# A change to a kernel

A Trainium2 kernel in raw Bass. Each change is traced through the code before it is run; then its result is given, and at the end why.

## The inputs

The reference program's inputs, by name, type and shape:

~~~text
x: float32 [3125, 256]
src: int32 [53125]
dst: int32 [53125]
L0_gnn_w: float32 [1]
L0_gnn_W1: float32 [64, 256]
L0_gnn_W2: float32 [32, 64]
L0_gnn_W3: float32 [256, 32]
L0_mix_Wq: float32 [256, 256]
L0_mix_Wkv: float32 [512, 256]
L0_mix_Wproj: float32 [256, 256]
L0_mix_bproj: float32 [256]
L0_ffn_router_w: float32 [8, 256]
L0_ffn_w1: float32 [8, 256, 256]
L0_ffn_b1: float32 [8, 256]
L0_ffn_w2: float32 [8, 256, 256]
L0_ffn_b2: float32 [8, 256]
~~~

## The kernel

This version passes the check below. Parts that the changes do not touch are left out, as marked.

~~~python
from contextlib import ExitStack
import concourse.bass as bass
import concourse.mybir as mybir
from concourse.alu_op_type import AluOpType as ALU
F32, F16, BF16 = mybir.dt.float32, mybir.dt.float16, mybir.dt.bfloat16
F32R = mybir.dt.float32r
I32, U32 = mybir.dt.int32, mybir.dt.uint32
ACT = mybir.ActivationFunctionType
AX_X = mybir.AxisListType.X
N, D = 3125, 256
NE = 53125
TP = 125
NT = N // TP
J = 5
G = NT // J
EC = NE // TP
P = 128
H1, H2 = 64, 32
NX = 8
HD = 32
NH = D // HD
# ... lines 22 to 28 stand in the diff
GT = TP // W
CODE = 16384
KW = 126
BLOCKS = [(0, 4), (4, 8), (8, 12), (12, 16), (16, 20), (20, 24), (24, 25)]
NBLK = len(BLOCKS)
HALF_TILES = 12
# ... lines 35 to 53 stand in the diff
        def sem(name):
            return ctx.enter_context(nc.semaphore(name))
        bank = [ctx.enter_context(nc.psum_tensor(f"bank{i}", [P, 512], F32)) for i in range(8)]
        agg = bank[0:3]
        lg_ps = bank[3]
# ... lines 59 to 65 left out
        xt_ps, hid_ps, y_ps = (y0, y1), (m0, m1), (h0, h1)
        class Region:
            def __init__(self, name, words):
                self.t, self.at, self.words = sb(name, [P, words]), 0, words
            def restart(self, at=0):
                self.at = at
                return self
            def take(self, rows, n, dt=F32):
                words = n if dt in (F32, I32) else (n + 1) // 2
                v = self.t[0:rows, self.at:self.at + words]
                self.at += words
                assert self.at <= self.words
                return v if dt == F32 else v.bitcast(dt)[:, 0:n]
        rows = sb("rows", [TP, NT, ROW])
        xb = rows[:, :, 0:D]
# ... lines 81 to 83 left out
        r.restart()
# ... lines 85 to 92 left out
        adjT_at = r.at
        adjT = r.take(P, 2 * NT * P, BF16).rearrange("p (s t n) -> p s t n", s=2, t=NT)
        r.restart(adjT_at)
# ... lines 96 to 101 left out
        assert r.at <= adjT_at + NT * P
        r.restart(adjT_at - 2 - NT * P // 2)
        eq = r.take(P, 4 * TP).rearrange("p (s n) -> p s n", s=2)
# ... lines 105 to 117 stand in the diff
        r.restart()
        spill_rows = r.take(TP, 3 * H1, BF16).rearrange("p (s h) -> p s h", s=3)
        spill_l = r.take(TP, TP, BF16)
        spill_t = r.take(TP, NT + 1, BF16)[:, 0:NT]
        spill_dst = r.take(TP, 1, I32)
        spill_rhs = r.take(TP, N + 1, BF16)[:, 0:N]
        WROW = 4 * D + 2
        r = Region("region_w", NX * WROW)
        src = r.take(TP, EC, I32)
# ... lines 127 to 133 left out
        r.restart()
        w_all = r.take(P, NX * WROW).rearrange("p (e f) -> p e f", e=NX)
        r = Region("region_c", 3 * WROW + 3 * D // 2 + 260)
        dst_rows = r.take(TP, NB * EC, I32).rearrange("p (b n) -> p b n", b=NB)
# ... lines 138 to 140 left out
        r.restart()
        wc = r.take(P, 3 * WROW).rearrange("p (s f) -> p s f", s=3)
        b2c = r.take(P, 3 * D, BF16).rearrange("p (s f) -> p s f", s=3)
        dst = sb("dst", [TP, EC], I32)
# ... lines 145 to 167 left out
        warm = sb("warm", [TP, 1])
        ones16 = sb("ones16", [P, P], BF16)
# ... lines 170 to 176 stand in the diff
        e_diff = sb("e_diff", [1, NX, NX])
        up_to = sb("up_to", [1, NX, NX])
        chunk_of = sb("chunk_of", [1, MC])
        chunk_row = sb("chunk_row", [1, MC])
        list_row = sb("list_row", [1, 2, NX + 1])
# ... lines 182 to 190 left out
        row_i = sb("row_i", [TP, NB], I32)
        start_f = sb("start_f", [TP, NB])
        start_i = sb("start_i", [TP, NB], I32)
        held = sb("held", [TP, 1])
        unheld = sb("unheld", [P, 1])
        spill = sb("spill", [P, 1], I32)
# ... lines 197 to 207 left out
        mv2 = sb("mv2", [TP, 2, J, 2])
        std2 = sb("std2", [TP, 2, J])
# ... lines 210 to 215 left out
        ex = sb("ex", [TP, J])
        exs = sb("exs", [TP, J])
        oh = sb("oh", [TP, J, 2, NX], BF16)
        ohs = sb("ohs", [TP, 2, NX])
# ... lines 220 to 226 stand in the diff
        expert_f = sb("expert_f", [1, 2, MC])
        prior = sb("prior", [1, 2, MC])
        first_row = sb("first_row", [1, 2, MC])
        expert_i = sb("expert_i", [1, 2 * MC], I32)
        row_of = sb("row_of", [1, 2 * MC], I32)
        edges_in, z_in, gnn_in, q_in, kv_in, mix_in, ffn_in = map(sem, (
            "edges_in", "z_in", "gnn_in", "q_in", "kv_in", "mix_in", "ffn_in"))
        x_in = [sem(f"x_in{g}") for g in range(G)]
        pool_set, pool_step, iotas_set, eps_set, dve_step, act_step = map(sem, (
            "pool_set", "pool_step", "iotas_set", "eps_set", "dve_step", "act_step"))
        stats_done, std_done, shift_done, xn_done, xn_added, bp_added = map(sem, (
            "stats_done", "std_done", "shift_done", "xn_done", "xn_added", "bp_added"))
        t1_ready, t1_copied, zk_ready, z_copied, q_read, qv_ready, k_read, v_read = map(sem, (
            "t1_ready", "t1_copied", "zk_ready", "z_copied", "q_read", "qv_ready", "k_read", "v_read"))
        k_done, qp_done, ctx_used, ctx_ready, ctx_masked, ctx_turned, ctx_back, mout_ready, mout_done = map(sem, (
            "k_done", "qp_done", "ctx_used", "ctx_ready", "ctx_masked", "ctx_turned", "ctx_back", "mout_ready", "mout_done"))
        zstep, zparts_done, ztab_stored = map(sem, ("zstep", "zparts_done", "ztab_stored"))
        codes_done, codes_stored, diag_done, first_ready, row_done, rows_landed, start_done = map(sem, (
            "codes_done", "codes_stored", "diag_done", "first_ready", "row_done", "rows_landed", "start_done"))
        wins_landed = [sem(f"wins_landed{b}") for b in range(NB)]
        rows_in = [sem(f"rows_in{b}") for b in range(NB)]
        value_done, held_done, held_ready, turned, keys_done, spill_known = map(sem, (
            "value_done", "held_done", "held_ready", "turned", "keys_done", "spill_known"))
        pad_zeroed, wident_done, koh_done, loh_done, chunk_ready, adj_done = map(sem, (
            "pad_zeroed", "wident_done", "koh_done", "loh_done", "chunk_ready", "adj_done"))
        turned_in = [sem(f"turned_in{s}") for s in range(2)]
        summed, agg_ready = map(sem, ("summed", "agg_ready"))
        den_ready, den_inv, widened, den_spread, qn_done, mix_ready, mix_added = map(sem, (
            "den_ready", "den_inv", "widened", "den_spread", "qn_done", "mix_ready", "mix_added"))
        spill_copied, spill_landed, spill_step, spill_ready, spill_summed = map(sem, (
            "spill_copied", "spill_landed", "spill_step", "spill_ready", "spill_summed"))
        h1_done, g2_ready, h2_act, h2_dve = map(sem, ("h1_done", "g2_ready", "h2_act", "h2_dve"))
        w_in, b2_in, b2_step, b2_done, rows_set, null_set, nulls_stored = map(sem, (
            "w_in", "b2_in", "b2_step", "b2_done", "rows_set", "null_set", "nulls_stored"))
        g3_ready, x2_done, stats2_done, var2_done, std2_done, shift2_done, tk_done = map(sem, (
            "g3_ready", "x2_done", "stats2_done", "var2_done", "std2_done", "shift2_done", "tk_done"))
        t3_ready, tkT_done, lg_ready, lg_read, diff_done, ex_done, oh_done, pos_ready, pos_read = map(sem, (
# ... lines 264 to 272 stand in the diff
        def column(tile):
            return (tile % HALF_TILES) * TP if tile < 2 * HALF_TILES else HALF_TILES * TP
# ... lines 275 to 283 left out
        def h2_at(lo, hi, step=1):
            return h2T.rearrange("p (s n) -> p s n", n=TP)[:, lo:hi:step, :]
        def ps_at(ps, lo, hi, step=1):
            return ps[:, 0:4 * TP].rearrange("p (s n) -> p s n", n=TP)[:, lo:hi:step, :]
        def block_out(i):
            if i == NBLK - 1:
                return lg_ps[0:H1, 0:TP]
# ... lines 291 to 294 left out
        def _(sp):
            def load_x(g):
                tiles = a["x"].rearrange("(g t p) d -> g p t d", p=TP, g=G)[g]
                sp.dma_start(xb[0:112, g * J:(g + 1) * J, :], tiles[0:112]).then_inc(x_in[g], 16)
                sp.dma_start(xb[112:TP, g * J:(g + 1) * J, :], tiles[112:TP]).then_inc(x_in[g], 16)
            for g in range(3):
                load_x(g)
            sp.dma_start(src, a["src"].rearrange("(p c) -> p c", p=TP)).then_inc(edges_in, 16)
            sp.dma_start(dst[:], a["dst"].rearrange("(p c) -> p c", p=TP)).then_inc(edges_in, 16)
            for g in range(3, G):
                load_x(g)
            sp.dma_start(wself[:], a["w"].rearrange("(a b) -> a b", a=1).to_broadcast([TP, 1])).then_inc(gnn_in, 16)
            sp.dma_start(w2g[0:H1, :], a["W2T"]).then_inc(gnn_in, 16)
            sp.dma_start(w2g[H1:2 * H1, :], a["W2T"]).then_inc(gnn_in, 16)
            for q in range(3):
                sp.dma_start(w3g[q * H2:(q + 1) * H2, :], a["W3T"]).then_inc(gnn_in, 16)
            sp.dma_start(b2own[:], a["b2"].rearrange("e (q f) -> (e q) f", f=NX * D // P)).then_inc(b2_in, 16)
            sp.dma_start(bp[:], a["bp"].rearrange("(a d) -> a d", a=1).to_broadcast([TP, D])).then_inc(mix_in, 16)
            sp.dma_start(wp[:], a["WpT"].rearrange("(k p) h -> p k h", p=P)).then_inc(mix_in, 16)
            sp.wait_ge(codes_done, 1)
# ... lines 315 to 323 stand in the diff
            for k in range(2):
                for at, name in ((k * D, "w1"), ((2 + k) * D, "w2")):
                    sp.dma_start(w_all[:, :, at:at + D], a[name].rearrange("e (k p) f -> k p e f", p=P)[k]
                                 ).then_inc(w_in, 16)
            sp.dma_start(w_all[:, :, 4 * D:WROW], a["b1T"].rearrange("p (e k) -> p e k", e=NX)).then_inc(w_in, 16)
            sp.wait_ge(b2_step, 5)
            sp.wait_ge(rows_set, 3)
            for s in range(3):
                sp.dma_start(b2all[s:s + 1, :, :].rearrange("a e d -> a (e d)"), b2part[:, s, :]).then_inc(b2_done, 16)
            def store_z(g):
                tiles = slice(g * J, (g + 1) * J)
                sp.wait_ge(zparts_done, g + 1)
                sp.dma_start(ztab.rearrange("(t p) h -> p t h", p=TP)[:, tiles, :],
# ... lines 337 to 339 left out
            sp.wait_ge(xn_done, NT)
            sp.wait_ge(ctx_used, NT)
            for t in range(NT):
                sp.wait_ge(adj_done, NBLK * (t + 1))
                if t >= 2:
                    sp.wait_ge(summed, t - 1)
                sp.dma_start_transpose(adjT[:, t % 2, :, :], adj[:, t % 2, :, :]).then_inc(turned_in[t % 2], 16)
                if t == 0:
# ... lines 348 to 369 stand in the diff
            nc.gpsimd.memset(ident[:], 0.0).then_inc(pool_step, 1)
            nc.gpsimd.memset(same_head[:], 1.0).then_inc(pool_step, 1)
            nc.gpsimd.memset(ones[:], 1.0)
            nc.gpsimd.memset(zeros[:], 0.0)
            nc.gpsimd.memset(ones16[:], 1.0)
            for s in range(2):
# ... lines 376 to 381 stand in the diff
            pool.wait_ge(pool_step, 2)
            nc.gpsimd.affine_select(out=ident[:], in_=ident[:], compare_op=ALU.not_equal, fill=1.0, base=0,
                                    pattern=[[-1, P]], channel_multiplier=1).then_inc(pool_set, 1)
            nc.gpsimd.iota(group_of[:], [[TP, NB]], base=0, channel_multiplier=1,
                           allow_small_or_imprecise_dtypes=True)
            nc.gpsimd.iota(group_dst[:], [[TP * W, NB]], base=0, channel_multiplier=W,
                           allow_small_or_imprecise_dtypes=True)
            nc.gpsimd.iota(iota16[:], [[1, P]], base=0, channel_multiplier=0,
                           allow_small_or_imprecise_dtypes=True)
            nc.gpsimd.iota(iota_x[:], [[0, J], [1, NX]], base=0, channel_multiplier=0,
                           allow_small_or_imprecise_dtypes=True).then_inc(iotas_set, 1)
            blocks = same_head[:].rearrange("p (b c) -> p b c", c=HD)
            nc.gpsimd.affine_select(out=blocks, in_=blocks, compare_op=ALU.is_ge, fill=0.0, base=0,
                                    pattern=[[-HD, P // HD], [0, HD]], channel_multiplier=1).then_inc(pool_step, 1)
            pool.wait_ge(pool_step, 3)
            nc.gpsimd.affine_select(out=blocks, in_=blocks, compare_op=ALU.is_ge, fill=0.0, base=HD - 1,
                                    pattern=[[HD, P // HD], [0, HD]], channel_multiplier=-1)
# ... lines 399 to 401 left out
            def set_tables():
                pool.wait_ge(rows_set, 3)
                nc.gpsimd.affine_select(out=before[:], in_=before[:], compare_op=ALU.is_gt, fill=0.0, base=0,
# ... lines 405 to 417 stand in the diff
                pool.wait_ge(rows_set, 4)
                nc.gpsimd.tensor_copy(rows[:, :, D], token_of[:]).then_inc(rows_set, 1)
            def keep(t):
                pool.wait_ge(xn_done, t + 1)
                nc.gpsimd.tensor_scalar(xb[:, t, :], xb[:, t, :], rstd1[:, t:t + 1], shift[:, t:t + 1], ALU.mult,
# ... lines 423 to 434 left out
            for t in range(NT):
                keep(t)
                if t == 10:
                    pool.wait_ge(row_done, 1)
                    for b in range(NB):
                        nc.gpsimd.indirect_dma_start(
                            dst_rows[:, b, :], None, a["dst"].rearrange("(p c) -> p c", p=TP),
                            bass.IndirectOffsetOnAxis(row_i[:, b:b + 1], 0)).then_inc(rows_in[b], 16)
                if t == 15:
                    pool.wait_ge(start_done, 1)
                    pool.wait_ge(codes_stored, 16)
                    for b in range(NB):
                        nc.gpsimd.indirect_dma_start(
                            win[:, b, :], None, codes,
                            bass.IndirectOffsetOnAxis(start_i[:, b:b + 1], 0)).then_inc(wins_landed[b], 16)
# ... lines 450 to 464 left out
            for t in range(NT):
# ... lines 466 to 469 left out
                nc.gpsimd.tensor_copy(wide[:, t % 2, :].rearrange("p (h a) -> p h a", a=HD),
                                      heads.to_broadcast([TP, NH, HD])).then_inc(widened, 1)
# ... lines 472 to 477 left out
            with pool.If(pool.value_load(spill[0:1, 0:1], min_val=0, max_val=1) > 0):
                pool.wait_ge(summed, NT)
                pool.sem_inc(spill_summed, 1)
                with pool.Fori(0, EC) as c:
                    pool.wait_ge(spill_summed, c + 1)
                    nc.gpsimd.tensor_copy(spill_dst, dst[:, bass.ds(c, 1)]).then_inc(spill_copied, 1)
                    pool.wait_ge(spill_copied, c + 1)
                    pool.sem_inc(passed, 1)
                    nc.gpsimd.indirect_dma_start(
                        spill_rows.rearrange("p s h -> p (s h)"), None, ztab,
                        bass.IndirectOffsetOnAxis(spill_dst, 0)).then_inc(spill_landed, 16)
                pool.wait_ge(spill_summed, EC + 1)
# ... lines 490 to 521 stand in the diff
            act.dma_start(wzkv[:, :, H1:H1 + 2 * D], a["WkvT"].rearrange("(k p) h -> p k h", p=P)).then_inc(kv_in, 16)
            act.dma_start(wq[:], a["WqT"].rearrange("(k p) h -> p k h", p=P)).then_inc(q_in, 16)
            act.wait_ge(eps_set, 1)
            nc.scalar.activation(warm[:], epsc[:], ACT.Sqrt)
            act.wait_ge(stats_done, 1)
            nc.scalar.activation(std[:, 0:J], mv[:, 0:J, 1], ACT.Sqrt, bias=epsc[:]).then_inc(std_done, 1)
# ... lines 528 to 551 left out
            for t in range(NT):
                if t in (1, 5):
                    lo, hi = (J, 3 * J) if t == 1 else (3 * J, NT)
                    act.wait_ge(stats_done, 2 if t == 1 else 3)
                    nc.scalar.activation(std[:, lo:hi], mv[:, lo:hi, 1], ACT.Sqrt, bias=epsc[:]).then_inc(std_done, 1)
# ... lines 557 to 559 left out
            def store_chunks(n):
# ... lines 561 to 568 left out
                to = adj[:, t % 2, :, 0:TP].rearrange("p t (c u) -> p c t u", u=W)[:, lo:hi, :, :]
# ... lines 570 to 596 left out
            def normalize_tokens(g):
                lo, hi = ROUT[g]
                act.wait_ge(shift2_done, g + 1)
                for j in range(hi - lo):
                    nc.scalar.activation(xb[:, lo + j, :], x2[:, g % 3, j, :], ACT.Identity,
                                         scale=rstd2[:, g % 2, j:j + 1], bias=shift2[:, g % 2, j:j + 1]).then_inc(tk_done, 1)
# ... lines 603 to 617 left out
            for g in range(NR):
                n = ROUT[g][1] - ROUT[g][0]
                if g + 1 < NR:
                    normalize_tokens(g + 1)
                act.wait_ge(diff_done, g + 1)
                nc.scalar.activation(ex[:, 0:n], ex[:, 0:n], ACT.Exp).then_inc(ex_done, 1)
                if g + 1 < NR:
                    copy_tokens(g + 1)
                if g + 2 < NR:
                    token_scale(g + 2)
            def copy_x(c):
                act.wait_ge(xt_ready, c + 1)
                if c >= 2:
                    act.wait_ge(hid_ready, c - 1)
                nc.scalar.copy(xT[:, c % 2, :], xt_ps[c % 2][:, 0:D]).then_inc(xT_done, 1)
            def gelu(c):
                act.wait_ge(hid_ready, c + 1)
                act.wait_ge(w_copied, c + 1)
                if c >= 2:
                    act.wait_ge(y_ready, c - 1)
                for f in range(2):
                    last = nc.scalar.activation(hT[:, c % 2, f * P:(f + 1) * P], hid_ps[c % 2][:, f * P:(f + 1) * P],
                                                ACT.Gelu, bias=wc[:, c % 3, 4 * D + f:4 * D + f + 1])
# ... lines 641 to 648 stand in the diff
                    copy_x(c + 1)
                gelu(c)
                if c < MC:
                    act.wait_ge(xch_in[c % XB], (c // XB + 1) * 16)
                    restore(c)
        @block.vector
        def _(dve):
            step = [0]
            def link(ins):
                step[0] += 1
# ... lines 659 to 669 left out
            def shifts(t0, t1, n):
                dve.wait_ge(std_done, n)
                link(nc.vector.reciprocal(rstd[:, t0:t1], std[:, t0:t1]))
                nc.vector.tensor_scalar(rstd1[:, t0:t1], rstd[:, t0:t1], 1.0, None, ALU.add)
                nc.vector.scalar_tensor_tensor(shift[:, t0:t1], mv[:, t0:t1, 0], -1.0, rstd[:, t0:t1], ALU.mult,
                                               ALU.mult).then_inc(shift_done, 1)
                dve.wait_ge(shift_done, n)
            def normalize(t):
                if t >= 2:
                    dve.wait_ge(t1_ready, t - 1)
                nc.vector.tensor_scalar(xn[:, t % 2, :], xb[:, t, :], rstd[:, t:t + 1], shift[:, t:t + 1],
                                        ALU.mult, ALU.add).then_inc(xn_done, 1)
# ... lines 682 to 701 left out
            def finish_codes():
# ... lines 703 to 705 left out
                nc.vector.tensor_scalar(diag, ident[0:TP, 0:TP], gid[:, 0:1], None, ALU.mult).then_inc(diag_done, 1)
# ... lines 707 to 842 left out
            def invert(t):
# ... lines 844 to 851 left out
                nc.vector.reciprocal(den[:, 1, heads], den[:, 0, heads]).then_inc(den_inv, 1)
            def divide(t):
# ... lines 854 to 856 left out
                nc.vector.tensor_tensor(qn[:, t % 2, :], spread_ps[:, 0:CB], qp_all[:, t, :],
                                        ALU.mult).then_inc(qn_done, 1)
# ... lines 859 to 891 left out
            def relu(to, got):
                return nc.vector.tensor_scalar(to, got, 0.0, None, ALU.max)
# ... lines 894 to 899 left out
            def chain(ins):
                link(ins)
            def add_graph(g):
# ... lines 903 to 915 left out
                for j in range(hi - lo):
                    last = nc.vector.bn_aggr(mv2[:, g % 2, j, :], stats2[:, g % 2, j, :])
                last.then_inc(var2_done, 1)
            def scale(g):
                lo, hi = ROUT[g]
                n = hi - lo
# ... lines 922 to 929 stand in the diff
            def choose(g):
                n = ROUT[g][1] - ROUT[g][0]
                dve.wait_ge(lg_ready, g + 1)
                nc.vector.tensor_copy(lg[:, 0:n, :].rearrange("p j x -> p (j x)"), lg_ps[0:TP, 0:n * NX]
# ... lines 934 to 937 left out
                chain(last)
                for j in range(n):
                    nc.vector.max_index(top_at[:, j, :], top[:, j, :], lg[:, j, :])
                nc.vector.tensor_tensor(ex[:, 0:n], top[:, 0:n, 1], top[:, 0:n, 0], ALU.subtract).then_inc(diff_done, 1)
                dve.wait_ge(diff_done, g + 1)
                chain(nc.vector.tensor_copy(top_atf[:, 0:n, :], top_at[:, 0:n, 0:2]))
                if g >= 1:
                    dve.wait_ge(pos_ready, g)
                for r2 in range(2):
                    last = nc.vector.tensor_tensor(oh[:, 0:n, r2, :], iota_x[:, 0:n, :],
                                                   top_atf[:, 0:n, r2:r2 + 1].to_broadcast([TP, n, NX]), ALU.is_equal)
                last.then_inc(oh_done, 1)
            def weigh(g):
                lo, hi = ROUT[g]
# ... lines 952 to 959 stand in the diff
                                        flat, ALU.add).then_inc(pos_read, 1)
                dve.wait_ge(pos_read, g + 1)
                chain(nc.vector.tensor_tensor(place[:, 0:n, :], place[:, 0:n, :],
# ... lines 963 to 969 stand in the diff
                                            ).then_inc(cum_done, 1)
            nc.vector.memset(cum[:], 0.0).then_inc(cum_done, 1)
# ... lines 972 to 974 left out
            scale(0)
            add_graph(1)
            for g in range(NR):
                if g + 1 < NR:
                    scale(g + 1)
                choose(g)
                if g + 2 < NR:
# ... lines 982 to 985 left out
            counts = lg_ps[0:1, 0:2 * NX].rearrange("p (r x) -> p r x", r=2)
            chain(nc.vector.tensor_copy(held_of[:], counts))
            nc.vector.tensor_tensor(list_row[:, :, 0:NX], held_of[:], base[0:1, :].rearrange("p (r x) -> p r x", r=2),
                                    ALU.add)
            chain(nc.vector.tensor_scalar(nch[:], held_of[:], 1.0 / P, (P - 1.0) / P - 0.5 + 0.25 / P, ALU.mult, ALU.add))
            chain(nc.vector.tensor_scalar(nch[:], nch[:], MAGIC, -MAGIC, ALU.add, ALU.add))
            for r2 in range(2):
                last = nc.vector.tensor_tensor(upto[:, r2, :, :], up_to[:], nch[:, r2:r2 + 1, :].to_broadcast([1, NX, NX]),
                                               ALU.mult)
            chain(last)
            chain(nc.vector.tensor_reduce(ends[:], upto[:], AX_X, ALU.add))
            for r2 in range(2):
                last = nc.vector.tensor_tensor(past[:, r2, :, :], ends[:, r2:r2 + 1, :].to_broadcast([1, MC, NX]),
                                               chunk_of[:].rearrange("p (c a) -> p c a", a=1).to_broadcast([1, MC, NX]),
                                               ALU.is_le)
            chain(last)
            chain(nc.vector.tensor_reduce(expert_f[:], past[:], AX_X, ALU.add))
            chain(nc.vector.scalar_tensor_tensor(list_row[:, :, 0:NX], ends[:], -float(P), list_row[:, :, 0:NX],
                                                 ALU.mult, ALU.add))
            chain(nc.vector.tensor_tensor(to_next[:], list_row[:, :, 1:NX + 1], list_row[:, :, 0:NX], ALU.subtract))
            for r2 in range(2):
                last = nc.vector.tensor_tensor(past[:, r2, :, :], past[:, r2, :, :],
                                               to_next[:, r2:r2 + 1, :].to_broadcast([1, MC, NX]), ALU.mult)
            chain(last)
            chain(nc.vector.tensor_reduce(prior[:], past[:], AX_X, ALU.add))
            for r2 in range(2):
                last = nc.vector.scalar_tensor_tensor(first_row[:, r2, :], prior[:, r2, :], list_row[:, r2, 0:1],
                                                      chunk_row[:], ALU.add, ALU.add)
            chain(last)
            nc.vector.tensor_copy(row_of[:], first_row[:].rearrange("p r c -> p (r c)"))
# ... lines 1016 to 1020 left out
            def copy_weights(c):
                e = dve.value_load(expert_i[0:1, c:c + 1], min_val=0, max_val=NX - 1)
                if c >= 3:
                    dve.wait_ge(y_ready, c - 2)
                nc.vector.tensor_copy(wc[:, c % 3, :].rearrange("p (a f) -> p a f", a=1), w_all[:, bass.ds(e, 1), :])
                nc.vector.tensor_copy(b2c[:, c % 3, :].rearrange("p (a f) -> p a f", a=1), b2all[:, bass.ds(e, 1), :]
                                      ).then_inc(w_copied, 1)
# ... lines 1028 to 1044 stand in the diff
                if c + 2 < NCH:
                    copy_weights(c + 2)
                dve.wait_ge(xch_in[c % XB], (c // XB + 1) * 16)
                weigh_rows(c)
        @block.tensor
        def _(pe):
# ... lines 1051 to 1054 left out
            def keep_clock(ps, n):
                for _ in range(n):
                    nc.tensor.matmul(ps[:], ones16[:], zeros[:], start=True, stop=True)
# ... lines 1058 to 1129 left out
            zero(lg_ps[:, CTX0:CTX0 + nctx], False).then_inc(ctx_ready, 1)
# ... lines 1131 to 1142 left out
            def add_up(t, i):
# ... lines 1144 to 1151 left out
                if i == 3:
                    first, end = rows_of(t)
                    to = agg[(t % HALF_TILES) // 4][first:end, (t % 4) * TP:(t % 4 + 1) * TP] if t < NT - 1 else \
# ... lines 1155 to 1227 left out
            zero(lg_ps[:, 0:TP], False).then_inc(agg_ready, 1)
# ... lines 1229 to 1232 left out
            def graph2(ps, tiles, first):
                for t in tiles:
                    half, end = rows_of(t)
                    q, at = quad_of(t)
                    to = 2 if t == NT - 1 else at - first
# ... lines 1238 to 1244 left out
            def graph3(g):
                lo, hi = ROUT[g]
                pe.wait_ge(h2_act, 1 if g < 3 else 2)
                if g >= 2:
                    pe.wait_ge(h2_dve, 1 if g < NR - 1 else 2)
                if g >= 1:
                    pe.wait_ge(x2_done, lo)
                for t in range(lo, hi):
                    q, at = quad_of(t)
# ... lines 1254 to 1314 left out
            pe.wait_ge(lg_read, NR)
            nc.tensor.matmul(lg_ps[0:1, 0:2 * NX], ones16[0:TP, 0:1], cum[:], start=True, stop=False)
            for j in range(ROUT[-1][1] - ROUT[-1][0]):
                last = nc.tensor.matmul(lg_ps[0:1, 0:2 * NX], ones16[0:TP, 0:1], oh[:, j, :, :].rearrange("p r x -> p (r x)"),
                                        start=False, stop=(j == ROUT[-1][1] - ROUT[-1][0] - 1))
            last.then_inc(cnt_ready, 1)
            def turn_rows(c):
                pe.wait_ge(xch_in[c % XB], (c // XB + 1) * 16)
                if c >= 2:
                    pe.wait_ge(xT_done, c - 1)
                for k in range(2):
                    last = nc.tensor.transpose(xt_ps[c % 2][:, k * P:(k + 1) * P], xch[:, c % XB, k * P:(k + 1) * P],
                                               ident[:])
                last.then_inc(xt_ready, 1)
            def first_layer(c):
                pe.wait_ge(xT_done, c + 1)
                pe.wait_ge(w_copied, c + 1)
                if c >= 2:
                    pe.wait_ge(gelu_done, c - 1)
                for f in range(2):
                    for k in range(2):
                        last = nc.tensor.matmul(hid_ps[c % 2][:, f * P:(f + 1) * P],
                                                wc[:, c % 3, k * D + f * P:k * D + (f + 1) * P],
                                                xT[:, c % 2, k * P:(k + 1) * P], start=(k == 0), stop=(k == 1))
                last.then_inc(hid_ready, 1)
            def second_layer(c):
                pe.wait_ge(gelu_done, c + 1)
                if c >= 2:
                    pe.wait_ge(ys_done, c - 1)
                nc.tensor.matmul(y_ps[c % 2][:, 0:D], ones16[:], b2c[:, c % 3, :], start=True, stop=False)
                for f in range(2):
                    last = nc.tensor.matmul(y_ps[c % 2][:, 0:D], hT[:, c % 2, f * P:(f + 1) * P],
                                            wc[:, c % 3, (2 + f) * D:(3 + f) * D], start=False, stop=(f == 1))
                last.then_inc(y_ready, 1)
            pe.wait_ge(pos_read, NR)
            pe.wait_ge(x2_done, NT)
            pe.wait_ge(tkT_done, copies_to(NR))
            pe.wait_ge(table_done, 1)
            keep_clock(m0, 20)
            turn_rows(0)
            turn_rows(1)
            first_layer(0)
            for c in range(NCH):
                if c + 2 < NCH:
                    turn_rows(c + 2)
                if c + 1 < NCH:
                    first_layer(c + 1)
                second_layer(c)
def kernel(**inputs):
    import numpy as np
    import concourse.bacc as bacc
    from concourse.bass_utils import run_bass_kernel_spmd
    g = {k: np.asarray(v) for k, v in inputs.items()}
# ... lines 1368 to 1377 left out
    a = {k: nc.dram_tensor(f"in_{k}", v.shape, mybir.dt.from_np(v.dtype), kind="ExternalInput").ap()
         for k, v in arrays.items()}
    out = nc.dram_tensor("out", (N, D), F32, kind="ExternalOutput").ap()
# ... lines 1381 to 1383 left out
~~~

## The check

Each version is built for the chip and then run in the instruction-level simulator with its race detector on. The run must end, and the outputs must be finite and agree with the reference within bounds. A version can fail by a data race, a semaphore race, a deadlock, NaN or inf, wrong values, a read of memory that it has not written, or a refusal by the build. The simulator fills memory that was never written with NaN and refuses most reads of bytes that still belong to an earlier tile. The race detector takes semaphore waits and drains, with what follows from them, as order. Queue order serves between TensorE's matmuls and transposes, except in the row-tile case below; on another engine it does not order a compute instruction's write after an earlier compute instruction's read, whatever the distance. It also counts as data races, when nothing orders them, two engines on one PSUM bank and 32-partition quadrant, reads included; two matmuls from different row tiles of one tiling mode into one bank and quadrant; and two Pool instructions in which different Q7 cores both read or both write the same 16 partitions, the cores being counted from each operand's start partition. A wait on an engine's compute instruction covers its earlier compute instructions. Most reads of SBUF or PSUM bytes last written under another tensor's name are refused, padding included.

## Change 1, to the kernel above

~~~diff
--- before.py
+++ after.py
@@ -22,7 +22,9 @@
 EPS = 1e-5
 MAGIC = 12582912.0
 CB = 2 * TP
-ROW = D + 5
+ROW = D + 6
+PART, WIDE = ROW, ROW + D
+TOKEN, NEXT, W_A, W_B, SPAN, MEAN = range(D, D + 6)
 W = 5
 NG = N // W
 NB = NG // TP
@@ -35,19 +37,19 @@
 MC = 32
 ROUT = [(0, 2), (2, 7), (7, 12), (12, 17), (17, 22), (22, 25)]
 NR = len(ROUT)
-BETWEEN, EARLY = 1, 13
-XB = 6
+XB = 8
 NCH = 2 * MC
 CAP = P + N + 3
 NULLS = MC - -(-N // P)
 RR = NX * CAP + NULLS * P
-NOWHERE = 4096.0
+NOWHERE = 65536.0
 CTX0 = 128
 assert NG == NB * TP and GT * W == TP and NE % TP == 0
 def build(nc, a, out):
     ztab = nc.dram_tensor("ztab", (N, 3 * H1), BF16, kind="Internal").ap()
     codes = nc.dram_tensor("codes", (NE, 1), F32, kind="Internal").ap()
-    xs = nc.dram_tensor("xs", (2 * RR, ROW), F32, kind="Internal").ap()
+    xs = nc.dram_tensor("xs", (RR, ROW), F32, kind="Internal").ap()
+    xs_next = nc.dram_tensor("xs_next", (RR, WIDE), F32, kind="Internal").ap()
     with ExitStack() as ctx:
         def sb(name, shape, dt=F32):
             return ctx.enter_context(nc.sbuf_tensor(name, shape, dt))
@@ -105,13 +107,13 @@
         rq = r.take(P, 4 * TP).rearrange("p (s n) -> p s n", s=2)
         assert r.at <= adjT_at - 2
         r.restart()
+        xch = r.take(P, XB * WIDE).rearrange("p (s d) -> p s d", s=XB)
+        r.restart()
         h1T = r.take(P, (HALF_TILES + 1) * TP)
         x2 = r.take(TP, 3 * J * D).rearrange("p (s j d) -> p s j d", s=3, j=J)
         tkT = r.take(P, 4 * J * TP).rearrange("p (s k n) -> p s k n", s=2, k=2)
         xT = r.take(P, 2 * D).rearrange("p (s d) -> p s d", s=2)
         hT = r.take(P, 2 * D).rearrange("p (s d) -> p s d", s=2)
-        ys = r.take(P, 4 * D).rearrange("p (s d) -> p s d", s=4)
-        xch = r.take(P, XB * ROW).rearrange("p (s d) -> p s d", s=XB)
         to_row = r.take(P, NCH, I32)
         past = r.take(1, 2 * MC * NX).rearrange("p (r c x) -> p r c x", r=2, c=MC)
         upto = r.take(1, 2 * NX * NX).rearrange("p (r x y) -> p r x y", r=2, x=NX)
@@ -170,7 +172,7 @@
         before = sb("before", [TP, TP], BF16)
         token_of = sb("token_of", [TP, NT])
         base = sb("base", [TP, 2 * NX])
-        null = sb("null", [P, ROW])
+        null = sb("null", [P, WIDE])
         b2own = sb("b2own", [P, NX * D // P])
         b2left = sb("b2left", [P, NX * D // P])
         b2part = sb("b2part", [P, 3, NX * D // P], BF16)
@@ -220,7 +222,7 @@
         cum = sb("cum", [TP, 2 * NX], BF16)
         place = sb("place", [TP, J, 2 * NX])
         slot_f = sb("slot_f", [TP, J, 2])
-        slot_i = sb("slot_i", [TP, NT, 2], I32)
+        slot_i = sb("slot_i", [TP, NT, 1], I32)
         held_of = sb("held_of", [1, 2, NX])
         nch = sb("nch", [1, 2, NX])
         ends = sb("ends", [1, 2, NX])
@@ -264,9 +266,9 @@
             "t3_ready", "tkT_done", "lg_ready", "lg_read", "diff_done", "ex_done", "oh_done", "pos_ready", "pos_read"))
         slot_done, cum_done, cnt_ready, table_done = map(sem, (
             "slot_done", "cum_done", "cnt_ready", "table_done"))
-        sent = [sem(f"sent{r2}") for r2 in range(2)]
+        sent = sem("sent")
         xch_in = [sem(f"xch_in{s}") for s in range(XB)]
-        added = [sem(f"added{s}") for s in range(4)]
+        added = [sem(f"added{s}") for s in range(XB)]
         xt_ready, xT_done, w_copied, hid_ready, gelu_done, y_ready, ys_done = map(sem, (
             "xt_ready", "xT_done", "w_copied", "hid_ready", "gelu_done", "y_ready", "ys_done"))
         passed, restored, below_done = sem("passed"), sem("restored"), sem("below_done")
@@ -315,9 +317,9 @@
             sp.dma_start(codes.rearrange("(p c) a -> p (c a)", p=TP), code).then_inc(codes_stored, 16)
             sp.dma_start(rw[:], a["rT"].rearrange("(k p) h -> p k h", p=P)).then_inc(ffn_in, 16)
             sp.wait_ge(null_set, 1)
-            for r2 in range(2):
-                sp.dma_start(xs[r2 * RR + NX * CAP:(r2 + 1) * RR, :].rearrange("(b p) d -> p b d", p=P),
-                             null[:].rearrange("p (a d) -> p a d", a=1).to_broadcast([P, NULLS, ROW])
+            for to, w in ((xs, ROW), (xs_next, WIDE)):
+                sp.dma_start(to[NX * CAP:RR, :].rearrange("(b p) d -> p b d", p=P),
+                             null[:, 0:w].rearrange("p (a d) -> p a d", a=1).to_broadcast([P, NULLS, w])
                              ).then_inc(nulls_stored, 16)
             sp.wait_ge(keys_done, 2)
             sp.wait_ge(codes_stored, 16)
@@ -348,22 +350,26 @@
                     store_z(G - 1)
                 if 2 <= t < 2 + 2 * NX:
                     r2, e = divmod(t - 2, NX)
-                    at = r2 * RR + e * CAP
-                    sp.dma_start(xs[at:at + P, :], null[:]).then_inc(nulls_stored, 16)
+                    to, w = ((xs, ROW), (xs_next, WIDE))[r2]
+                    sp.dma_start(to[e * CAP:e * CAP + P, :], null[:, 0:w]).then_inc(nulls_stored, 16)
             def load_chunk(c):
-                at = sp.value_load(row_of[0:1, c:c + 1], min_val=0, max_val=2 * RR - P)
+                at = sp.value_load(row_of[0:1, c:c + 1], min_val=0, max_val=RR - P)
                 if c >= XB:
-                    sp.wait_ge(ys_done, c - XB + 1)
-                sp.dma_start(xch[:, c % XB, :], xs[bass.ds(at, P), :]).then_inc(xch_in[c % XB], 16)
+                    sp.wait_ge(added[c % XB], c // XB * 16)
+                if c < MC:
+                    sp.dma_start(xch[:, c % XB, 0:ROW], xs[bass.ds(at, P), :]).then_inc(xch_in[c % XB], 16)
+                else:
+                    sp.dma_start(xch[:, c % XB, :], xs_next[bass.ds(at, P), :]).then_inc(xch_in[c % XB], 16)
             sp.wait_ge(table_done, 1)
             sp.wait_ge(nulls_stored, (2 + 2 * NX) * 16)
-            sp.wait_ge(sent[0], NT * 16)
+            sp.wait_ge(sent, NT * 16)
             for c in range(NCH):
                 if c == MC:
-                    sp.wait_ge(sent[1], NT * 16)
+                    for s in range(XB):
+                        sp.wait_ge(added[s], len(range(s, MC, XB)) * 16)
                 load_chunk(c)
-            for s in range(4):
-                sp.wait_ge(added[s], NCH // 4 * 16)
+            for s in range(XB):
+                sp.wait_ge(added[s], len(range(s, NCH, XB)) * 16)
         @block.gpsimd
         def _(pool):
             nc.gpsimd.memset(epsc[:], EPS).then_inc(eps_set, 1)
@@ -376,6 +382,7 @@
                 nc.gpsimd.memset(vb[:, s, :, P:P + 1], 1.0)
             nc.gpsimd.memset(before[:], 1.0).then_inc(rows_set, 1)
             nc.gpsimd.memset(null[:, 0:D], 0.0)
+            nc.gpsimd.memset(null[:, ROW:WIDE], 0.0)
             nc.gpsimd.memset(null[:, D:ROW], NOWHERE).then_inc(null_set, 1)
             nc.gpsimd.memset(b2all[:], 0.0).then_inc(rows_set, 1)
             nc.gpsimd.memset(rows[:, :, D:ROW], 0.0).then_inc(rows_set, 1)
@@ -405,13 +412,13 @@
                                         pattern=[[1, TP]], channel_multiplier=-1)
                 nc.gpsimd.iota(token_of[:], [[TP, NT]], base=0, channel_multiplier=1,
                                allow_small_or_imprecise_dtypes=True).then_inc(rows_set, 1)
-                nc.gpsimd.iota(base[:], [[RR, 2], [CAP, NX]], base=P, channel_multiplier=0,
+                nc.gpsimd.iota(base[:], [[0, 2], [CAP, NX]], base=P, channel_multiplier=0,
                                allow_small_or_imprecise_dtypes=True)
                 nc.gpsimd.iota(e_diff[:], [[1, NX], [-1, NX]], base=0, channel_multiplier=0,
                                allow_small_or_imprecise_dtypes=True)
                 nc.gpsimd.iota(chunk_of[:], [[1, MC]], base=0, channel_multiplier=0,
                                allow_small_or_imprecise_dtypes=True)
-                nc.gpsimd.iota(list_row[:, :, NX], [[RR, 2]], base=NX * CAP + NULLS * P - MC * P, channel_multiplier=0,
+                nc.gpsimd.iota(list_row[:, :, NX], [[0, 2]], base=NX * CAP + NULLS * P - MC * P, channel_multiplier=0,
                                allow_small_or_imprecise_dtypes=True)
                 nc.gpsimd.iota(chunk_row[:], [[P, MC]], base=0, channel_multiplier=0,
                                allow_small_or_imprecise_dtypes=True).then_inc(rows_set, 1)
@@ -490,32 +497,28 @@
             for b in range(NB):
                 pool.wait_ge(rows_in[b], 16)
                 pool.wait_ge(wins_landed[b], 16)
-            def send(t, r2):
-                nc.gpsimd.indirect_dma_start(xs, bass.IndirectOffsetOnAxis(slot_i[:, t, r2:r2 + 1], 0),
-                                             rows[:, t, :], None).then_inc(sent[r2], 16)
+            def send(t):
+                nc.gpsimd.indirect_dma_start(xs, bass.IndirectOffsetOnAxis(slot_i[:, t, 0:1], 0),
+                                             rows[:, t, :], None).then_inc(sent, 16)
             for g, (lo, hi) in enumerate(ROUT):
                 pool.wait_ge(tk_done, hi)
                 pool.wait_ge(slot_done, g + 1)
                 for t in range(lo, hi):
-                    send(t, 0)
-                for t in range(g * BETWEEN, (g + 1) * BETWEEN if g < NR - 1 else EARLY):
-                    send(t, 1)
-            def add_rows(c):
+                    send(t)
+            def hand_on(c):
                 pool.wait_ge(ys_done, c + 1)
-                to = bass.IndirectOffsetOnAxis(to_row[:, c:c + 1], 0)
-                if c < MC:
-                    nc.gpsimd.indirect_dma_start(out, to, ys[:, c % 4, :], None, bounds_check=N - 1, oob_is_err=False
-                                                 ).then_inc(added[c % 4], 16)
-                else:
-                    nc.gpsimd.indirect_dma_start(out, to, ys[:, c % 4, :], None, bounds_check=N - 1, oob_is_err=False,
-                                                 compute_op=ALU.add).then_inc(added[c % 4], 16)
-            for c in range(NCH):
-                if c == MC:
-                    for s in range(4):
-                        pool.wait_ge(added[s], MC // 4 * 16)
-                add_rows(c)
-                if c % 2 == 0 and c // 2 + EARLY < NT:
-                    send(c // 2 + EARLY, 1)
+                nc.gpsimd.indirect_dma_start(xs_next, bass.IndirectOffsetOnAxis(to_row[:, c:c + 1], 0),
+                                             xch[:, c % XB, :], None, bounds_check=RR - 1, oob_is_err=False
+                                             ).then_inc(added[c % XB], 16)
+            def write_rows(c):
+                pool.wait_ge(ys_done, c + 1)
+                nc.gpsimd.indirect_dma_start(out, bass.IndirectOffsetOnAxis(to_row[:, c:c + 1], 0),
+                                             xch[:, c % XB, PART:WIDE], None, bounds_check=N - 1, oob_is_err=False
+                                             ).then_inc(added[c % XB], 16)
+            for c in range(MC):
+                hand_on(c)
+            for c in range(MC, NCH):
+                write_rows(c)
         @block.scalar
         def _(act):
             act.dma_start(wzkv[:, :, 0:H1], a["W1T"].rearrange("(k p) h -> p k h", p=P)).then_inc(z_in, 16)
@@ -641,8 +644,8 @@
                 last.then_inc(gelu_done, 1)
             def restore(c):
                 s = c % XB
-                nc.scalar.activation(xch[:, s, 0:D], xch[:, s, 0:D], ACT.Identity, scale=xch[:, s, D + 3:D + 4],
-                                     bias=xch[:, s, D + 4:D + 5]).then_inc(restored, 1)
+                nc.scalar.activation(xch[:, s, PART:WIDE], xch[:, s, 0:D], ACT.Identity,
+                                     scale=xch[:, s, SPAN:SPAN + 1], bias=xch[:, s, MEAN:MEAN + 1]).then_inc(restored, 1)
             copy_x(0)
             for c in range(NCH):
                 if c + 1 < NCH:
@@ -922,8 +925,8 @@
                 dve.wait_ge(std2_done, g + 1)
                 if g >= 2:
                     dve.wait_ge(tk_done, ROUT[g - 2][1])
-                nc.vector.tensor_scalar(rows[0:TP, lo:hi, D + 3], std2[:, g % 2, 0:n], 1.0, None, ALU.add)
-                nc.vector.tensor_copy(rows[0:TP, lo:hi, D + 4], mv2[:, g % 2, 0:n, 0])
+                nc.vector.tensor_scalar(rows[0:TP, lo:hi, SPAN], std2[:, g % 2, 0:n], 1.0, None, ALU.add)
+                nc.vector.tensor_copy(rows[0:TP, lo:hi, MEAN], mv2[:, g % 2, 0:n, 0])
                 chain(nc.vector.reciprocal(rstd2[:, g % 2, 0:n], std2[:, g % 2, 0:n]))
                 nc.vector.scalar_tensor_tensor(shift2[:, g % 2, 0:n], mv2[:, g % 2, 0:n, 0], -1.0, rstd2[:, g % 2, 0:n],
                                                ALU.mult, ALU.mult).then_inc(shift2_done, 1)
@@ -952,8 +955,8 @@
                 n = hi - lo
                 dve.wait_ge(ex_done, g + 1)
                 chain(nc.vector.tensor_scalar(exs[:, 0:n], ex[:, 0:n], 1.0, None, ALU.add))
-                chain(nc.vector.reciprocal(rows[0:TP, lo:hi, D + 1], exs[:, 0:n]))
-                chain(nc.vector.tensor_tensor(rows[0:TP, lo:hi, D + 2], rows[0:TP, lo:hi, D + 1], ex[:, 0:n], ALU.mult))
+                chain(nc.vector.reciprocal(rows[0:TP, lo:hi, W_A], exs[:, 0:n]))
+                chain(nc.vector.tensor_tensor(rows[0:TP, lo:hi, W_B], rows[0:TP, lo:hi, W_A], ex[:, 0:n], ALU.mult))
                 dve.wait_ge(pos_ready, g + 1)
                 flat = base[:].rearrange("p (a n) -> p a n", a=1).to_broadcast([TP, n, 2 * NX])
                 nc.vector.tensor_tensor(place[:, 0:n, :], pos_ps[0:TP, 0:n * 2 * NX].rearrange("p (j n) -> p j n", j=n),
@@ -963,7 +966,8 @@
                                               oh[:, 0:n].rearrange("p j r x -> p j (r x)"), ALU.mult))
                 chain(nc.vector.tensor_reduce(slot_f[:, 0:n, :], place[:, 0:n, :].rearrange("p j (r x) -> p j r x", r=2),
                                               AX_X, ALU.add))
-                nc.vector.tensor_copy(slot_i[0:TP, lo:hi, :], slot_f[:, 0:n, :]).then_inc(slot_done, 1)
+                nc.vector.tensor_copy(rows[0:TP, lo:hi, NEXT], slot_f[:, 0:n, 1])
+                nc.vector.tensor_copy(slot_i[0:TP, lo:hi, :], slot_f[:, 0:n, 0:1]).then_inc(slot_done, 1)
                 if g + 1 < NR:
                     chain(nc.vector.tensor_reduce(ohs[:], oh[:, 0:n].rearrange("p j r x -> p r x j"), AX_X, ALU.add))
                     nc.vector.tensor_tensor(cum[:], cum[:], ohs[:].rearrange("p r x -> p (r x)"), ALU.add
@@ -1028,17 +1032,12 @@
             def weigh_rows(c):
                 s = c % XB
                 dve.wait_ge(y_ready, c + 1)
+                goal, weight = (NEXT, W_A) if c < MC else (TOKEN, W_B)
+                nc.vector.tensor_copy(to_row[:, c:c + 1], xch[:, s, goal:goal + 1])
                 if c < MC:
                     dve.wait_ge(restored, c + 1)
-                if c >= 4:
-                    dve.wait_ge(added[c % 4], c // 4 * 16)
-                nc.vector.tensor_copy(to_row[:, c:c + 1], xch[:, s, D:D + 1])
-                if c < MC:
-                    nc.vector.scalar_tensor_tensor(ys[:, c % 4, :], y_ps[c % 2][:, 0:D], xch[:, s, D + 1:D + 2],
-                                                   xch[:, s, 0:D], ALU.mult, ALU.add).then_inc(ys_done, 1)
-                else:
-                    nc.vector.tensor_scalar(ys[:, c % 4, :], y_ps[c % 2][:, 0:D], xch[:, s, D + 2:D + 3], None,
-                                            ALU.mult).then_inc(ys_done, 1)
+                nc.vector.scalar_tensor_tensor(xch[:, s, PART:WIDE], y_ps[c % 2][:, 0:D], xch[:, s, weight:weight + 1],
+                                               xch[:, s, PART:WIDE], ALU.mult, ALU.add).then_inc(ys_done, 1)
             copy_weights(0)
             copy_weights(1)
             for c in range(NCH):
~~~

### Trace

1. The hunks, in order.
   - Constants: ROW goes from 261 to 262, WIDE = 518, PART = 262. TOKEN..MEAN are columns 256..261.
   - BETWEEN and EARLY go, XB is 8, NOWHERE is 65536. MC stays 32 and NCH 64.
   - DRAM: `xs` becomes (RR, 262), and `xs_next` (RR, 518) is new.
   - `xch` moves to the start of its region, under `h1T` and `x2`; `ys` goes.
   - `null` widens to 518, and `slot_i` becomes [TP, NT, 1].
   - `sent` is one semaphore, and `added` has eight.
   - SP: null stores go to both tables. `load_chunk` waits on `added`. The c == MC wait changes, and so do the tail waits.
   - Pool: one new memset, `base` and `list_row` iotas with step 0, sends only for choice 0, then `hand_on` and `write_rows`.
   - ACT: `restore` writes PART:WIDE.
   - DVE: `scale` and `weigh` use the column names, NEXT is stored, and `weigh_rows` adds in place into `xch`.

2. Is NOWHERE outside both bounds? NULLS = 32 - 25 = 7, so RR = 8 * 3256 + 896 = 26944. `hand_on` has `bounds_check=RR - 1` = 26943 and `write_rows` has N - 1 = 3124. 65536 exceeds both, is exact in fp32 and fits int32. Null rows are dropped in both phases.

3. Is `null` written in full before it is stored? Columns 0:256 and 262:518 get 0.0, and 256:262 gets NOWHERE with `.then_inc(null_set, 1)` on the last memset; a wait on that covers the two earlier ones. SP waits `null_set` >= 1. The stores are 2 + 16 = 18, and SP waits `(2 + 2 * NX) * 16` = 288, the full total. The counts agree.

4. Does the moved `xch` overwrite live data? It takes 8 * 518 = 4144 words. `h1T` takes 13 * 125 = 1625 words and `x2` runs from 1625 to 5465, so `xch` overlies both but stops short of `tkT`. The first load follows `sp.wait_ge(sent, NT * 16)`. The sends follow `pool.wait_ge(tk_done, hi)` up to 25, and `tk_done` is incremented by the ACT instruction that reads `x2`. That ACT work in turn waits `shift2_done`, which follows the DVE statistics of `x2`. `h1T` feeds the graph layers that produce `x2`. The views share one region tensor, so the name does not change. The overlay is ordered.

5. NEXT and the sends. `nc.vector.tensor_copy(rows[0:TP, lo:hi, NEXT], slot_f[:, 0:n, 1])` comes just before the `slot_i` copy that increments `slot_done`, so the Pool wait on `slot_done` covers both. `slot_f` was ordered by `chain`. Its next overwrite follows later `chain` waits, which cover both reads. With base step 0 the slots stay below 26944, exact in fp32. `sent` reaches 25 * 16 = 400, and only that total is awaited.

6. Row starts: `list_row[:, :, NX]` = 26048 + 896 - 4096. Chunk 25, the earliest unused one, starts at 26048, and chunk 31 starts at 26816 = RR - P. The new `max_val=RR - P` fits. Chunk reads stay inside written lists and null blocks.

7. One slot through phase 1. Load 0 fills `xch[:, 0, 0:ROW]`. PE turns it, and `restore(0)` writes PART:WIDE from columns 0:256 with SPAN and MEAN. DVE waits `restored` >= 1 and then adds y * W_A in place, incrementing `ys_done`. `hand_on(0)` reads all 518 columns after `ys_done` >= 1. Every column has a writer. Load 8 waits `added[0]` >= 16, that is `hand_on(0)` landed, which follows all the readers of slot 0. `to_row[:, c]` is copied before the instruction that increments `ys_done`. No race shows here.

8. The boundary c == MC is next. SP now runs, before load 32:
   `for s in range(XB): sp.wait_ge(added[s], len(range(s, MC, XB)) * 16)`.
   Each length is 4, so every `added[s]` must reach 64. For s = 6 that means chunks 6, 14, 22 and 30; for s = 7 it means 7, 15, 23 and 31. So load 32 is not issued until `hand_on(30)` and `hand_on(31)` have landed. Question: does any engine need load 32 before it produces chunks 30 and 31?

9. PE's printed loop is unchanged:
   `if c + 2 < NCH: turn_rows(c + 2)`, then `first_layer(c + 1)`, then `second_layer(c)`.
   - Trip c = 0 turns chunk 2, whose load is free (2 < 8).
   - Trip c = 6 turns chunk 8, whose load needs `added[0]` >= 16, from chunk 0. `second_layer(0)` ran six trips earlier, so it moves.
   - Trip c = 29 turns chunk 31, whose load needs `added[7]` >= 48, through chunk 23. It moves, and `second_layer(29)` follows.
   - Trip c = 30 begins with `turn_rows(32)`, whose first line is `pe.wait_ge(xch_in[c % XB], (c // XB + 1) * 16)`: `xch_in[0]` >= 80. Loads 0, 8, 16 and 24 give 64. The missing 16 come from load 32 alone.

10. Following the chain from that wait: load 32 waits `added[6]` >= 64. The last 16 come from `hand_on(30)`, which waits `ys_done` >= 31. That increment is made by `weigh_rows(30)` after `dve.wait_ge(y_ready, c + 1)`, here `y_ready` >= 31. `y_ready` number 31 comes from `second_layer(30)`, which sits on the PE queue after `turn_rows(32)` in the same trip. PE takes its waits in order, and the reorder the Trainium skill's TensorE page describes only pulls weight loads ahead of matmuls; matmuls stay in program order. So `second_layer(30)` cannot run, and the cycle closes: PE waits on SP, SP on Pool, Pool on DVE, DVE on PE.

11. Could another increment break the cycle? `xch_in[0]` is incremented only by `load_chunk`, `added` only by `hand_on` and `write_rows`, and `ys_done` only in `weigh_rows`. In the old code the boundary wait was on `sent[1]`. Its last sends were issued up to c = 22 of the Pool loop, independent of chunk 31, so the two-chunk lookahead was harmless then. None of the new cycle depends on data: NCH = 64 trips always run. Other lookaheads, such as `copy_weights(c + 2)` and `copy_x(c + 1)`, only add waiters.

12. Remaining places. The scalar operands `weight:weight + 1`, SPAN and MEAN are fp32 [P, 1]. The in-place STT has one PSUM input and SBUF inputs that all start at partition 0, which is legal. `null[:, 0:w]` broadcasts are plain SP copies. In phase 2, loads bring all of WIDE, and `write_rows` would write each token once. The region size line is not printed, but the region loses `ys` and a trailing `xch`, so the assert is not threatened.

13. Weighing: steps 2 to 7 show no earlier race, and no build rule is broken in the printed lines. The certain fault on every schedule is the PE lookahead into chunk 32 against SP's barrier on all of phase 1. The forecast is that the run will stall with PE at `turn_rows(32)`.

Verdict before the run: it deadlocks (chance of passing: 3 in 100).

### Result

The version deadlocked.

~~~text
DeadlockException: Deadlock detected!
simulate(): machine quiescent with 7 timeline(s) still parked — deadlock:
  Core 0: DVE waits for PE, PE waits for SP, SP waits for PL, PL waits for DVE.
  The program has branches, so an instruction said to be still to come may never run.
  Core 0: DVE is stuck at I-5325 (TensorCopy, kernel.py:1036): y_ready (Sem242) is 30 and must be >= 31. PE I-9357 (Matmult, kernel.py:1345) would add 1, but comes 11 instructions after I-9343, where PE is stuck; 33 more instructions would add to it.
  Core 0: PE is stuck at I-9343 (EventSemaphore, just before kernel.py:1325): xch_in0 (Sem221) is 64 and must be >= 80. SP I-689 (DMACopy, kernel.py:362) would add 16, but comes 5 instructions after I-674, where SP is stuck; 3 more instructions would add to it.
  Core 0: SP is stuck at I-674 (EventSemaphore, just before kernel.py:356): added6 (Sem235) is 48 and must be >= 64. PL I-1696 (DMACopy, kernel.py:510) would add 16, but comes 1 instruction after I-1695, where PL is stuck; 4 more instructions would add to it.
  Core 0: PL is stuck at I-1695 (RegisterMove, just before kernel.py:510): ys_done (Sem243) is 30 and must be >= 31. DVE I-5327 (TensorScalarPtr, kernel.py:1039) would add 1, but comes 1 instruction after I-5325, where DVE is stuck; 33 more instructions would add to it.
  Core 0: ACT is stuck at I-2964 (EventSemaphore, just before kernel.py:635): xt_ready (Sem237) is 32 and must be >= 33. PE I-9345 (Matmult, kernel.py:1325) would add 1, but comes 2 instructions after I-9343, where PE is stuck; 31 more instructions would add to it.
~~~

## Trying a fix

Steps 8 to 10 found it: PE's xch_in0 wait (64 of 80) is turn_rows(32), held by SP's added6 wait (48 of 64), Pool's ys_done and DVE's y_ready (both 30 of 31). PE's turn_rows(33) and first_layer(32) and ACT's copy_x(32) also precede chunk 31's work, so all four move behind it.

~~~diff
--- before.py
+++ after.py
@@ -649,5 +649,5 @@
             copy_x(0)
             for c in range(NCH):
-                if c + 1 < NCH:
+                if c + 1 < NCH and c + 1 != MC:
                     copy_x(c + 1)
                 gelu(c)
@@ -655,4 +655,6 @@
                     act.wait_ge(xch_in[c % XB], (c // XB + 1) * 16)
                     restore(c)
+                if c + 1 == MC:
+                    copy_x(MC)
         @block.vector
         def _(dve):
@@ -1355,9 +1357,13 @@
             first_layer(0)
             for c in range(NCH):
-                if c + 2 < NCH:
+                if c + 2 < NCH and c + 2 not in (MC, MC + 1):
                     turn_rows(c + 2)
-                if c + 1 < NCH:
+                if c + 1 < NCH and c + 1 != MC:
                     first_layer(c + 1)
                 second_layer(c)
+                if c + 1 == MC:
+                    turn_rows(MC)
+                    turn_rows(MC + 1)
+                    first_layer(MC)
 def kernel(**inputs):
     import numpy as np
~~~

PE now issues second_layer(31), and ACT gelu(31) and restore(31), before either needs load 32. SP's barrier can then open. Each chunk is still turned, copied and multiplied once and in order, so every semaphore count holds; copy_weights(32) and copy_weights(33) wait only for y_ready 30 and 31. The remaining risk is a fault hidden behind the stall: the first reads of xs_next, phase 2 values, or an overlay of the shifted region views in left-out lines. Chance of passing: 87 in 100.

The patched version passed the check.

The pass confirms that the patched waits can all be met and that the check finds no fault behind the stall; the patched version was not run on a chip. The patch cures the fault and adds no order beyond what the barrier forces, since load 32 waits for all of chunk 31's work anyway. The lookahead is lost only at that boundary. The ACT hunk and the PE hunk were tested only together. The printed lines show no other place to mend.

## Why change 1 failed

The rule is that work a barrier waits for must not stand, on any in-order queue, behind a wait for what the barrier releases. It comes from the code's waits and the queues' order. Before the change the boundary waited on `sent[1]`, whose last sends followed chunk 22. A chip would hang too: the Trainium skill's page on debugging hangs names unsatisfiable semaphore waits as a cause.

The trace in hindsight. The forecast before the change was run was right, and steps 8 to 10 decided it.

One side remark is false. Step 11 says that other lookaheads, `copy_x(c + 1)` among them, "only add waiters". The true fact: at c = 31, ACT meets `copy_x(32)`, which needs `xt_ready` >= 33, before `gelu(31)`, and `second_layer(31)` needs `gelu_done` >= 32. With PE alone reordered, that would close a second cycle (not run). The patched version moves `copy_x(MC)` behind `restore(31)` too.

Steps 4 and 12 rest partly on left-out lines, the `x2` producers and the region's size. The build went through, and the patched version passed the whole check, which supports both.

To carry over. When a change adds a barrier that waits for all of one phase before the next phase's first load, check each consumer's lookahead across that boundary: any engine that waits for the next phase's data ahead of work the barrier needs closes a cycle.
